# A change to a kernel

A Trainium2 kernel in raw Bass. Each change is traced through the code before it is run; then its result is given, and at the end why.

## The inputs

From the reference program:

~~~python
kernel_name = 'mk_hybrid_d1_jaxref_r4_ea9ce1'
~~~

The reference program's inputs, by name, type and shape:

~~~text
L0_attn_a_x: float32 [4, 1024, 512]
L0_attn_a_in_proj_w: float32 [2192, 512]
L0_attn_a_conv_w: float32 [1152, 4]
L0_attn_a_conv_b: float32 [1152]
L0_attn_a_dt_bias: float32 [16]
L0_attn_a_A_log: float32 [16]
L0_attn_a_D: float32 [16]
L0_attn_a_norm_w: float32 [1024]
L0_attn_a_out_proj_w: float32 [512, 1024]
L0_attn_b_in_proj_w: float32 [512, 2368]
L0_attn_b_conv_w: float32 [1280, 4]
L0_attn_b_conv_b: float32 [1280]
L0_attn_b_A_log: float32 [64]
L0_attn_b_D: float32 [64]
L0_attn_b_dt_bias: float32 [64]
L0_attn_b_norm_w: float32 [1024]
L0_attn_b_out_proj_w: float32 [1024, 512]
L0_ffn_in_gamma: float32 [512]
L0_ffn_in_beta: float32 [512]
L0_ffn_agg_w: float32 [512, 512]
L0_ffn_agg_b: float32 [512]
L0_ffn_pn_gamma: float32 [512]
L0_ffn_pn_beta: float32 [512]
L0_ffn_d1_w: float32 [512, 2048]
L0_ffn_d1_b: float32 [2048]
L0_ffn_d2_w: float32 [2048, 512]
L0_ffn_d2_b: float32 [512]
L0_ffn_bc_w: float32 [512, 512]
L0_ffn_bc_b: float32 [512]
L0_ffn_gate_w: float32 [512, 512]
L0_ffn_gate_b: float32 [512]
L0_ffn_out_gamma: float32 [512]
L0_ffn_out_beta: float32 [512]
~~~

## The kernel

This version passes the check below. Parts that the changes do not touch are left out, as marked.

~~~python
from contextlib import ExitStack
import concourse.bass as bass
from concourse import mybir
F32 = mybir.dt.float32
F32R = mybir.dt.float32r
BF16 = mybir.dt.bfloat16
ALU = mybir.AluOpType
ACT = mybir.ActivationFunctionType
P = 128
DM = 512
KD = DM // P
E = 1024
KE = E // P
BATCH, SEQ = 4, 1024
TOK = BATCH * SEQ
# ... lines 16 to 18 left out
TAPS = 4
# ... lines 20 to 40 left out
class Mixer:
    def __init__(self, tag, heads, head_dim, state, eps, gate_scale, conv_scale, gate_first):
        self.tag, self.H, self.HP, self.N = tag, heads, head_dim, state
        self.eps, self.gate_scale, self.conv_scale, self.gate_first = eps, gate_scale, conv_scale, gate_first
# ... lines 45 to 48 left out
        self.blocks = [(E + b * P, P) for b in range(KE + 2 * state // P)]
        self.dt_col = 2 * E + 2 * state
# ... lines 51 to 60 left out
def build_constants(nc, ctx, ffn):
# ... lines 62 to 85 left out
    with nc.Block() as block:
        @block.scalar
        def _(act):
            with nc.allow_non_contiguous_dma(reason="small vectors"):
                for name, dst in c["ffn"].items():
                    if name != "d1_b":
                        act.dma_start(dst[:], ffn[name].rearrange("(k p) -> p k", p=P)).then_inc(c["ffn_loaded"], 16)
# ... lines 93 to 97 left out
        def _(pool):
            k = [0]
            def step(ins):
                ins.then_inc(made, 1)
# ... lines 102 to 128 left out
        def _(dve):
# ... lines 130 to 142 left out
def mixer_phase(nc, cfg, c, mem, psum, x_src, x_dst, w):
    H, HP, N, NS = cfg.H, cfg.HP, cfg.N, cfg.slots
    NB = len(cfg.blocks)
    NSET, R = cfg.sets, cfg.rows
    FOLD = 2 * N == P
    PADDED = HP < 32
# ... lines 149 to 154 left out
    with ctx:
        def sb(name, shape, dt=F32):
            return ctx.enter_context(nc.sbuf_tensor(f"{cfg.tag}_{name}", shape, dt))
        signals = []
        def sig(name):
            signals.append(ctx.enter_context(nc.semaphore(f"{cfg.tag}_{name}")))
            return signals[-1]
        w_in = sb("w_in", [P, KD, cfg.proj])
        w_out = sb("w_out", [P, KE, DM])
        conv_w = sb("conv_w", [P, NB, TAPS])
        conv_b = sb("conv_b", [P, NB])
        norm_w = sb("norm_w", [P, KE])
        dt_bias = sb("dt_bias", [P, H])
        a_log = sb("a_log", [P, H])
        a_low, a_high = sb("a_low", [P, H]), sb("a_high", [P, H])
        d_skip = sb("d_skip", [P, H])
        x_in = sb("x_in", [P, 2, DM])
# ... lines 172 to 179 left out
        xs = sb("xs", [P, KE, SUP])
        bcs = sb("bcs", [P, 2, SUP])
        z_raw = sb("z_raw", [P, KE, SUP])
        zs = sb("zs", [P, KE, SUP])
        raw, sp_e = sb("raw", [P, 2, H]), sb("sp_e", [P, 2, H])
        dt = sb("dt", [P, 2, H])
        a_step = sb("a_step", [P, 2, H])
        aa = sb("aa", [P, 2, NS, 4, 8])
        xt = sb("xt", [P, 2, E])
        bt = sb("bt", [P, 2, N])
        xdt = sb("xdt", [P, 2, H // 2, 48]) if PADDED else sb("xdt", [P, 2, H, HP])
        cs3 = sb("cs3", [P, 3, 2, H])
        e3 = sb("e3", [P, 3, 2, H])
# ... lines 193 to 196 left out
        y1 = sb("y1", [P, E])
        skip = sb("skip", [P, E])
        xw = sb("xw", [P, E])
        state = sb("state", [P, E // 2]) if FOLD else sb("state", [P, E])
        e_fold = sb("e_fold", [P, 2, H // 2]) if FOLD else None
        yz = sb("yz", [P, KE, P])
        sq = sb("sq", [P, KE, P])
        rs = sb("rs", [P, P])
        rv, rr, rt = sb("rv", [P, 1]), sb("rr", [P, 1]), sb("rt", [P, 1])
# ... lines 206 to 212 stand in the diff
        res_loaded = [sig("res_loaded0"), sig("res_loaded1")]
        stored = [sig("stored0"), sig("stored1")]
        v_chain = sig("v_chain")
        a_chain = sig("a_chain")
        var_ready = sig("var_ready")
        r0_ready = sig("r0_ready")
        xn_ready = sig("xn_ready")
        work_full = sig("work_full")
# ... lines 221 to 263 left out
        blocks = [f"blk{b}" for b in range(NB)]
        fill0, fill1 = spread(["dt"] + blocks, NS), spread(["z1", "z2"], NS)
        b_and_g = ["BG"] if FOLD else ["BT", "GT"]
        def state_steps(j):
            return [f"state{j}"] if FOLD else [f"state{j}a", f"state{j}b"]
# ... lines 269 to 297 left out
        pro_steps = ["xnT0", "xnT1", "dt"] + blocks + ["z0", "z1", "z2", "sums", "small0"]
# ... lines 299 to 311 left out
        FIRST = len(pro_steps)
        LOOP = FIRST + len(first_uses)
        LAST = LOOP + (NSUP - 2) * len(loop_uses)
        def prologue():
            return Section(pro_steps, 0, 0, None, 0, 1, None)
        def first():
            return Section(first_uses, FIRST, FIRST % 2, 0, 1, 2, (pro_steps[-2:], None, 0))
# ... lines 319 to 330 left out
        def freed(eng, name, i, n):
# ... lines 332 to 358 left out
            elif name[:5] == "state":
# ... lines 360 to 363 left out
                eng.wait_ge(rv_ready, FREE + i * 2 + (name == "rt0"))
            elif name in ("out0", "pout"):
                eng.wait_ge(out_done, FREE + i * 2 + (name == "out0"))
            else:
                raise ValueError(name)
        with nc.Block() as block:
            @block.sync
            def _(sp):
# ... lines 372 to 391 stand in the diff
                def load_res(i, j):
                    sp.wait_ge(stored[j], STORED + 16 * i)
                    sp.dma_start(x_res[:, j, :], tile_src[2 * i + j]).then_inc(res_loaded[j], 16)
                def store(i, j):
                    sp.wait_ge(out_done, FREE + 2 * i + j + 1)
                    sp.dma_start(tile_dst[2 * i + j], x_res[:, j, :]).then_inc(stored[j], 16)
                def step(i, m, prev, nxt):
                    if m is not None:
                        load_x(m)
# ... lines 401 to 406 left out
                load_x(1)
                load_res(0, 0)
                step(0, 2, None, 1)
                with sp.Fori(0, NSUP - 3) as r:
# ... lines 411 to 414 left out
                for s in stored:
                    sp.wait_ge(s, STORED + 16 * NSUP)
            @block.tensor
            def _(pe):
                def project(dst, col, m):
                    for k in range(KD):
                        mm = nc.tensor.matmul(dst, w_in[:, k, col:col + m], xnT[:, k, :],
# ... lines 422 to 428 left out
                def use(name, sec):
# ... lines 430 to 442 left out
                    elif name == "dt":
                        pe.wait_ge(xnT_ready, FREE + 2 * n + 2)
                        for j in range(2):
                            for k in range(KD):
                                mm = nc.tensor.matmul(bank[:, j * H:(j + 1) * H], xnT[:, k, j * P:(j + 1) * P],
                                                      w_in[:, k, cfg.dt_col:cfg.dt_col + H],
                                                      start=(k == 0), stop=(k == KD - 1))
                    elif name[:3] == "blk":
                        col, m = cfg.blocks[int(name[3:])]
                        mm = project(bank[0:m, 0:SUP], col, m)
# ... lines 453 to 469 left out
                    elif name == "sums":
                        pe.wait_ge(aa_ready, n + 1)
                        for k, tri in enumerate((tri_le, tri_gt, ones)):
                            mm = nc.tensor.matmul(bank[:, k * 2 * H:(k + 1) * 2 * H], tri[:],
# ... lines 474 to 478 left out
                    elif name[:5] == "small":
# ... lines 480 to 486 left out
                    elif name[:4] == "yoff":
                        j, q = int(name[4]), "ab".index(name[5])
                        pe.wait_ge(state_ready, FREE + 2 * (2 * i + j))
                        if FOLD:
                            c_half = bcs[N:P, 0, j * P:(j + 1) * P] if q else bcs[0:N, 1, j * P:(j + 1) * P]
                            mm = nc.tensor.matmul(bank[:, :], c_half, state[q * N:(q + 1) * N, :], start=True, stop=True)
                        else:
                            mm = nc.tensor.matmul(bank[:, :], bcs[0:N, 1, j * P:(j + 1) * P],
                                                  state[0:N, q * 512:(q + 1) * 512], start=True, stop=True)
                    elif name[:5] == "state":
# ... lines 497 to 506 left out
                    elif name in ("rs0", "prs"):
                        pe.wait_ge(sq_done, FREE + 2 * (2 * i + (name == "rs0")))
                        for b in range(KE):
# ... lines 510 to 515 left out
                    else:
                        pe.wait_ge(yz_done, FREE + 2 * (2 * i + (name == "out0")))
                        for k in range(KE):
                            mm = nc.tensor.matmul(bank[:, :], yz[:, k, :], w_out[:, k, :],
                                                  start=(k == 0), stop=(k == KE - 1))
# ... lines 521 to 537 left out
                def ydiag_slot(tile, j, s):
                    pe.wait_ge(m_ready, FREE + tile * NS + s + 1)
                    if PADDED:
                        for odd in range(2):
                            for q in range(4):
                                mm = nc.tensor.matmul(ybank[32 * q:32 * q + 32, s * P:(s + 1) * P],
                                                      xdt[:, j, 4 * s + q, 16 * odd:16 * odd + 32],
                                                      decay[:, slot_buffer(j, s), 2 * q + odd, :],
                                                      start=False, stop=True, skip_group_check=True)
                    else:
                        for b in range(4):
                            for q in range(2):
                                mm = nc.tensor.matmul(ybank[64 * q:64 * q + 64, (4 * s + b) * P:(4 * s + b + 1) * P],
                                                      xdt[:, j, 8 * s + 2 * b + q, :],
# ... lines 552 to 554 left out
                def ident_add(tile):
                    pe.wait_ge(y1x_ready, FREE + tile + 1)
                    pe.wait_ge(yz_done, FREE + 2 * tile)
                    if not cfg.gate_first:
                        pe.wait_ge(sq_done, FREE + 2 * tile)
                    for b in range(KE):
# ... lines 561 to 564 left out
                def run(sec, steps):
                    for name in steps:
                        if is_use(name):
                            use(name, sec)
                        elif name[:5] == "ident":
                            ident_add(2 * sec.i + int(name[5]))
                        else:
                            kind, s = name.split(".")
                            j = int(kind[-1])
                            if kind[:3] == "seg":
                                seg_pair(2 * sec.i + j, int(s))
                            else:
                                if s == "0":
# ... lines 578 to 586 stand in the diff
                run(last_but_one(), schedule(True, True))
                run(last(), schedule(True, False))
                run(epilogue(), epi_steps)
            @block.scalar
            def _(act):
                steps = Steps()
                def link(ins):
                    ins.then_inc(a_chain, 1)
                    act.wait_ge(a_chain, steps.next())
                def norm_rsqrt(m):
                    act.wait_ge(var_ready, m + 1)
                    link(nc.scalar.activation(ln_r[:], ln_v[:], ACT.Ln))
                    nc.scalar.activation(ln_r[:], ln_r[:], ACT.Exp, scale=-0.5).then_inc(r0_ready, 1)
# ... lines 600 to 608 left out
                def block_copy(sec, b):
                    m = cfg.blocks[b][1]
# ... lines 611 to 615 left out
                    nc.scalar.activation(cv[0:m, b, :], bank[0:m, 0:SUP], ACT.Identity, bias=conv_b[0:m, b:b + 1],
                                         scale=conv_w[0:m, b, TAPS - 1:TAPS]).then_inc(tap_ready, 1)
# ... lines 618 to 622 left out
                def silus(sec):
# ... lines 624 to 626 left out
                    nc.scalar.activation(xs[:], cv[:, 0:KE, :], ACT.Silu).then_inc(silu_done, 1)
                    act.wait_ge(y1_ready, FREE + 4 * n)
                    if FOLD:
                        nc.scalar.activation(bcs[:, 0, :], cv[:, KE, :], ACT.Silu)
                        nc.scalar.activation(bcs[0:N, 1, :], cv[N:P, KE, :], ACT.Silu).then_inc(silu_done, 1)
                    else:
                        nc.scalar.activation(bcs[:], cv[:, KE:NB, :], ACT.Silu).then_inc(silu_done, 1)
                def gate_silu(i):
                    act.wait_ge(yz_done, FREE + 4 * i)
                    nc.scalar.activation(zs[:], z_raw[:], ACT.Silu, scale=cfg.gate_scale
# ... lines 637 to 662 left out
                def square(tile):
                    for half in range(2):
# ... lines 665 to 668 left out
                        src = yz[:, cols, :] if cfg.gate_first else \
                            ybank[:, half * 512:(half + 1) * 512].rearrange("p (b t) -> p b t", b=4)
                        nc.scalar.activation(sq[:, cols, :], src, ACT.Square).then_inc(sq_done, 1)
# ... lines 672 to 684 left out
                def supertile(sec, prev, nxt):
# ... lines 686 to 714 left out
                    for p in range(NP):
# ... lines 716 to 718 left out
                            slot_exp(sec, 1, 2 * p + 2)
                            slot_exp(sec, 1, 2 * p + 3)
                        if p == 0 and sec.ln is not None:
                            norm_rsqrt(sec.ln)
                        if nxt:
                            fills(sec, fill1[2 * p + 1])
                    if nxt:
                        sums_exp(sec.n)
# ... lines 727 to 740 stand in the diff
                for b in range(NB):
                    block_copy(sec, b)
                for k in range(3):
                    z_copy(sec, f"z{k}")
                norm_rsqrt(1)
                sums_exp(0)
                silus(sec)
                supertile(first(), False, True)
# ... lines 749 to 760 left out
            def _(dve):
                steps = Steps()
                def link(ins):
                    ins.then_inc(v_chain, 1)
                    dve.wait_ge(v_chain, steps.next())
                def norm_stats(n):
                    dve.wait_ge(x_loaded, 16 * n + 16)
                    nc.vector.bn_stats(stats[:, 0, :], x_in[:, 0, :])
                    link(nc.vector.bn_stats(stats[:, 1, :], x_in[:, 1, :]))
                    nc.vector.memset(carrier[:], 0.0)
                    nc.vector.bn_aggr(mv[:, 0, :], stats[:, 0, :])
                    link(nc.vector.bn_aggr(mv[:, 1, :], stats[:, 1, :]))
                    nc.vector.tensor_scalar(ln_v[:], mv[:, :, 1], LN_EPS, None, ALU.add).then_inc(var_ready, 1)
                def norm_apply(n):
                    dve.wait_ge(r0_ready, n + 1)
                    newton_rsqrt(dve, nc, link, ln_r[:], ln_v[:], ln_t[:])
                    dve.wait_ge(xnT_ready, FREE + 2 * n)
                    for j in range(2):
                        nc.vector.tensor_scalar(xn[:, j, :], x_in[:, j, :], mv[:, j, 0:1], ln_r[:, j:j + 1],
                                                ALU.subtract, ALU.mult).then_inc(xn_ready, 1)
                def dt_raw(sec):
                    dve.wait_ge(work_full, sec.full("dt"))
                    nc.vector.tensor_tensor(raw[:], sec.bank("dt")[:, 0:2 * H].rearrange("p (j h) -> p j h", j=2),
                                            dt_bias[:].unsqueeze(1).to_broadcast([P, 2, H]), ALU.add
# ... lines 785 to 788 left out
                def dt_finish(sec):
# ... lines 790 to 792 left out
                    link(nc.vector.tensor_tensor(a_step[:], dt[:], a_low[:].unsqueeze(1).to_broadcast([P, 2, H]),
                                                 ALU.mult))
                    link(nc.vector.tensor_scalar(a_step[:], a_step[:], -1.0, FLOOR, ALU.mult, ALU.max))
                    link(nc.vector.tensor_tensor(a_step[:], a_step[:], a_high[:].unsqueeze(1).to_broadcast([P, 2, H]),
                                                 ALU.mult))
                def conv_blocks(sec, group):
                    dve.wait_ge(tap_ready, FREE + sec.n * NB + group[-1] + 1)
                    for t in range(HALO):
                        for b in group:
                            m = cfg.blocks[b][1]
                            ins = nc.vector.scalar_tensor_tensor(
                                out=cv[0:m, b, :], in0=pre[0:m, b, t:t + SUP], scalar=conv_w[0:m, b, t:t + 1],
                                in1=cv[0:m, b, :], op0=ALU.mult, op1=ALU.add)
                            if t == HALO - 1:
                                ins.then_inc(conv_done, 1)
                            else:
                                ins.then_inc(v_chain, 1)
# ... lines 810 to 823 left out
                def next_decays(sec):
                    n = sec.n
                    dve.wait_ge(hilo_ready, FREE + 2 * n)
                    steps4 = a_step[:].rearrange("p j (g e) -> p (j g) e", e=8).unsqueeze(2).to_broadcast(
# ... lines 828 to 832 left out
                def make_xdt(sec, j):
# ... lines 834 to 838 left out
                    if PADDED:
                        xt4 = xt[:, j, :].rearrange("p (h o q) -> p h o q", o=2, q=HP)
                        dt4 = dt[:, j, :].rearrange("p (h o) -> p h o", o=2)
                        for odd in range(2):
                            ins = nc.vector.tensor_tensor(xdt[:, j, :, 32 * odd:32 * odd + HP], xt4[:, :, odd, :],
                                                          dt4[:, :, odd:odd + 1].to_broadcast([P, H // 2, HP]),
                                                          ALU.mult)
                        ins.then_inc(xdt_done, 1)
                    else:
                        nc.vector.tensor_tensor(xdt[:, j], xt[:, j, :].rearrange("p (h q) -> p h q", h=H),
                                                dt[:, j, :].unsqueeze(2).to_broadcast([P, H, HP]), ALU.mult
                                                ).then_inc(xdt_done, 1)
                def sums(sec):
                    dve.wait_ge(work_full, sec.full("sums"))
                    dve.wait_ge(e3_ready, FREE + sec.n)
                    nc.vector.tensor_copy(cs3[:].rearrange("p a j h -> p (a j h)"), sec.bank("sums")[:, 0:6 * H]
                                          ).then_inc(cs3_ready, 1)
                def masked_gt(sec):
# ... lines 857 to 860 left out
                    nc.vector.tensor_tensor(gt[:], sec.bank(b_and_g[-1])[:, GCOL:GCOL + 2 * P].rearrange("p (j l) -> p j l", j=2),
                                            tri_le[:].unsqueeze(1).to_broadcast([P, 2, P]), ALU.mult
                                            ).then_inc(gt_ready, 1)
                def small_sums(sec, j):
                    dve.wait_ge(work_full, sec.full(f"small{j}"))
                    sums_of = sec.bank(f"small{j}")[0:R, 0:NSET * P]
# ... lines 867 to 871 left out
                def exponent_sides(tile):
# ... lines 873 to 880 left out
                    nc.vector.tensor_tensor(c["rhs"][0][0:R], l_side[0:R, 0].unsqueeze(1).to_broadcast([R, 8, P]),
                                            c["of_head"][0:R].unsqueeze(2).to_broadcast([R, 8, P]), ALU.mult
                                            ).then_inc(rhs_ready[0], 1)
                def from_state(sec, j):
                    tile = 2 * sec.i + j
                    for q in range(2):
# ... lines 887 to 893 left out
                        hh = H // 2
                        nc.vector.tensor_tensor(y1[:, q * 512:(q + 1) * 512].rearrange("p (h q) -> p h q", h=hh),
                                                sec.bank(name)[:, :].rearrange("p (h q) -> p h q", h=hh),
                                                e3[:, 0, j, q * hh:(q + 1) * hh].unsqueeze(2).to_broadcast([P, hh, HP]),
                                                ALU.mult).then_inc(y1_ready, 1)
                def slot_mult(sec, j, s):
# ... lines 900 to 904 left out
                    nc.vector.tensor_tensor(d, d, gt[:, j].unsqueeze(1).to_broadcast([P, 8, P]), ALU.mult
                                            ).then_inc(m_ready, 1)
                def state_add(sec, j):
                    tile = 2 * sec.i + j
                    dve.wait_ge(dec_done, FREE + tile + 1)
                    if FOLD:
                        dve.wait_ge(work_full, sec.full(f"state{j}"))
                        nc.vector.tensor_tensor(state[:], state[:], sec.bank(f"state{j}")[:, :], ALU.add
                                                ).then_inc(state_ready, 2)
                        return
                    for q in range(2):
                        name = f"state{j}" + "ab"[q]
                        dve.wait_ge(work_full, sec.full(name))
                        half = state[0:N, q * 512:(q + 1) * 512]
# ... lines 919 to 933 left out
                def rms_var(sec, name):
                    dve.wait_ge(work_full, sec.full(name))
                    nc.vector.tensor_scalar(rv[:], sec.bank(name)[:, 0:1], 1.0 / E, cfg.eps, ALU.mult, ALU.add
# ... lines 937 to 946 left out
                def supertile(sec, prev, nxt):
# ... lines 948 to 992 left out
                    for p in range(NP):
# ... lines 994 to 996 left out
                        if p == 0 and sec.ln is not None:
                            norm_stats(sec.ln)
                        if p == min(1, NP - 1) and sec.ln is not None:
                            norm_apply(sec.ln)
                    if nxt:
                        sums(sec)
                        small_sums(sec, 0)
                    state_add(sec, 1)
                    gate(sec, 1)
                    if nxt:
                        exponent_sides(2 * sec.n)
# ... lines 1008 to 1033 stand in the diff
                    conv_blocks(sec, list(range(b, min(b + 2, NB))))
                next_decays(sec)
                keep_column(sec)
                halo(sec)
                norm_stats(1)
                norm_apply(1)
# ... lines 1040 to 1045 stand in the diff
                with dve.Fori(0, NSUP - 3) as r:
                    steps.section(r * per + base)
                    supertile(body(r), True, True)
                    assert steps.n == per, (steps.n, per)
                steps.section((NSUP - 3) * per + base)
                supertile(last_but_one(), True, True)
                supertile(last(), True, False)
                sec = epilogue()
                square_sums(sec, "prs")
# ... lines 1055 to 1058 left out
            def _(pool):
                def second_rhs(tile):
                    pool.wait_ge(l_side_ready, tile + 1)
                    nc.gpsimd.tensor_tensor(c["rhs"][1][:], l_side[:, 1].unsqueeze(1).to_broadcast([P, 8, P]),
                                            c["of_head"][:].unsqueeze(2).to_broadcast([P, 8, P]), ALU.mult
                                            ).then_inc(rhs_ready[1], 1)
                def tile_steps(i, j):
# ... lines 1066 to 1069 left out
                    if j == 0:
                        pool.wait_ge(kcol_ready, i + 1)
                        nc.gpsimd.tensor_tensor(e3[:, 0:3:2, 0, :], e3[:, 0:3:2, 0, :],
                                                kcol[:].unsqueeze(2).to_broadcast([P, 2, H]), ALU.mult
                                                ).then_inc(kept, 1)
                        pool.wait_ge(kept, FREE + i + 1)
                        if FOLD:
                            pool.wait_ge(dec_done, FREE + tile)
                            for q in range(2):
                                rows, heads = slice(q * N, (q + 1) * N), slice(q * H // 2, (q + 1) * H // 2)
                                one = ones[rows, 0:H].rearrange("p (j h) -> p j h", j=2)
                                ins = nc.gpsimd.tensor_tensor(e_fold[rows], e3[rows, 2, :, heads], one, ALU.mult)
                            ins.then_inc(folded, 1)
                            pool.wait_ge(folded, FREE + i + 1)
                    pool.wait_ge(xt_ready, FREE + 4 * i + 2 * j + 2)
                    nc.gpsimd.tensor_tensor(skip[:].rearrange("p (h q) -> p h q", h=H),
                                            xt[:, j, :].rearrange("p (h q) -> p h q", h=H),
                                            d_skip[:].unsqueeze(2).to_broadcast([P, H, HP]), ALU.mult
# ... lines 1088 to 1093 left out
                    if PADDED:
                        xw4 = xw[:].rearrange("p (h o q) -> p h o q", o=2, q=HP)
                        e4 = e3[:, 1, j, :].rearrange("p (h o) -> p h o", o=2)
                        for odd in range(2):
                            ins = nc.gpsimd.tensor_tensor(xw4[:, :, odd, :], xdt[:, j, :, 32 * odd:32 * odd + HP],
                                                          e4[:, :, odd:odd + 1].to_broadcast([P, H // 2, HP]), ALU.mult)
                        ins.then_inc(xw_ready, 1)
                    else:
                        nc.gpsimd.tensor_tensor(xw[:].rearrange("p (h q) -> p h q", h=H), xdt[:, j],
                                                e3[:, 1, j, :].unsqueeze(2).to_broadcast([P, H, HP]), ALU.mult
                                                ).then_inc(xw_ready, 1)
                    pool.wait_ge(xw_ready, FREE + tile + 1)
                    by_head = state[:].rearrange("p (h q) -> p h q", q=HP)
                    decays = e_fold[:, j, :] if FOLD else e3[:, 2, j, :]
                    nc.gpsimd.tensor_tensor(by_head, by_head,
                                            decays.unsqueeze(2).to_broadcast([P, H // 2 if FOLD else H, HP]), ALU.mult
# ... lines 1110 to 1116 stand in the diff
        clear_signals(nc, signals)
def ffn_phase(nc, tag, c, psum, x_src, x_dst, w):
    K_STEPS, HID = 4, 2048
    KH = HID // P
    COLS = 32
    NQ = P // COLS
    MB = KH // NQ
    NT = 4
    GT = NT * P
    GROUPS = TOK // GT
    AHEAD = 3
    RAW = 2
    PLACES = ("mean", "var", "d1", "hid", "d2", "col")
    PRODUCTS = [(1, 3, 2, 1, 2, 1), (0, 1, 1, 1, 2, 1), (0, 1, 1, 1, 2, 1), (1, 3, 2, 1, 2, 1)]
    TILES = {"mean": (0,), "var": (1, 2), "d1": (3,)}
    assert GROUPS == 2 * BATCH and AHEAD < K_STEPS and sum(map(sum, PRODUCTS)) == RAW * KD * KD
    EPS = 1e-6
    ident = c["ident"]
    src_t = x_src.rearrange("(g t p) d -> g p t d", p=P, t=NT)
    dst_t = x_dst.rearrange("(g t p) d -> g p t d", p=P, t=NT)
    ctx = ExitStack()
    with ctx:
        def sb(name, shape, dt=F32):
            return ctx.enter_context(nc.sbuf_tensor(f"{tag}_{name}", shape, dt))
        signals = []
        def sig(name):
            signals.append(ctx.enter_context(nc.semaphore(f"{tag}_{name}")))
            return signals[-1]
# ... lines 1145 to 1149 left out
        x_in, x_res0 = [sb(f"x_in{k}", [P, NT, DM]) for k in range(2)], sb("x_res", [P, NT, DM])
# ... lines 1151 to 1182 left out
        x_loaded = [sig("x_loaded0"), sig("x_loaded1")]
# ... lines 1184 to 1194 left out
        msg_ready = sig("msg_ready")
        stats_ready, shift_ready = sig("stats_ready"), sig("shift_ready")
        x1_ready, x1T_full, x1T_ready = sig("x1_ready"), sig("x1T_full"), sig("x1T_ready")
        gate_full, gate_taken, raw_ready = sig("gate_full"), sig("gate_taken"), sig("raw_ready")
        o_ready, o_full = sig("o_ready"), sig("o_full")
        stats2_ready, r_out_ready = sig("stats2_ready"), sig("r_out_ready")
        res_beta, tq_ready, done = sig("res_beta"), sig("tq_ready"), sig("done")
        with nc.Block() as block:
# ... lines 1203 to 1210 stand in the diff
                        sp.wait_ge(stored[n % 2], 16 * (n // 2))
                    elif n == 1:
                        sp.wait_ge(delta_full, K_STEPS + 2)
                    sp.dma_start(x_res[n % 2][:], src_t[n]).then_inc(res_loaded[n % 2], 16)
                def store(n):
                    sp.wait_ge(done, NT * (n + 1))
                    sp.dma_start(dst_t[n], x_res[n % 2][:]).then_inc(stored[n % 2], 16)
                sp.dma_start(last[:], x_src.rearrange("(b s) d -> b s d", b=BATCH)[:, SEQ - 1, :]
                             ).then_inc(last_loaded, 16)
                sp.dma_start(agg_w[:], w["agg_w"].rearrange("(k p) n -> p k n", p=P)).then_inc(w_agg, 16)
                load_x(0)
                sp.dma_start(d1_w[:], w["d1_w"].rearrange("(k p) n -> p k n", p=P)).then_inc(w_d1, 16)
                sp.dma_start(gate_w[:], w["gate_w"].rearrange("(k p) n -> p k n", p=P)).then_inc(w_gate, 16)
                sp.dma_start(d2_w[:], w["d2_w"].rearrange("(k p) n -> p k n", p=P)).then_inc(w_d2, 16)
                load_x(1)
                sp.dma_start(bc_w[:], w["bc_w"].rearrange("(k p) n -> p k n", p=P)).then_inc(w_bc, 16)
                for dst, name in ((gamma_row, "out_gamma"), (beta_row, "out_beta")):
# ... lines 1228 to 1243 stand in the diff
            def _(pe):
                def prepare(n, t):
                    pe.wait_ge(x1_ready, NT * n + t + 1)
                    if NT * n + t >= 2:
                        pe.wait_ge(x1T_ready, NT * n + t - 1)
                    for k in range(KD):
                        mm = nc.tensor.transpose(work[t % 2][:, k * P:(k + 1) * P], x1[:, t, k * P:(k + 1) * P],
                                                 ident[:])
                    mm.then_inc(x1T_full, 1)
# ... lines 1253 to 1263 left out
                def beside(step, place):
                    if 1 <= step < AHEAD:
                        for t in TILES.get(place, ()):
                            prepare(step, t)
                    for _ in range(PRODUCTS[step][PLACES.index(place)]):
# ... lines 1269 to 1283 left out
                def to_columns(count):
                    pe.wait_ge(delta_ready, count)
                    for m in range(KD):
                        mm = nc.tensor.matmul(col_ps[:, m * BATCH:(m + 1) * BATCH], delta_rows[:, m * P:(m + 1) * P],
                                              batch_of[:], start=True, stop=True)
                    mm.then_inc(col_full, 1)
                pe.wait_ge(rows_ready, 1)
                for k in range(KD):
# ... lines 1292 to 1299 stand in the diff
                to_columns(1)
                for step in range(K_STEPS):
                    pe.wait_ge(th_ready, step + 1)
                    for k in range(KD):
# ... lines 1304 to 1309 stand in the diff
                    for k in range(KD):
                        mm = nc.tensor.matmul(var_ps, c["mean_w"][:], sq[:, k, :], start=(k == 0), stop=(k == KD - 1))
                    mm.then_inc(var_full, 1)
                    beside(step, "var")
                    pe.wait_ge(t_ready, step + 2)
                    if step == 0:
                        pe.wait_ge(w_d1, 16)
                    for k in range(KD):
# ... lines 1318 to 1338 left out
                    beside(step, "col")
# ... lines 1340 to 1343 left out
                for n in range(GROUPS):
                    nx, ah = n + RAW, n + AHEAD
                    if nx < GROUPS:
                        logits(nx, 0)
                        logits(nx, 1)
                    for t in range(NT):
                        back(n, t)
                        if ah < GROUPS:
                            prepare(ah, t)
                    if nx < GROUPS:
                        logits(nx, 2)
                        logits(nx, 3)
            @block.scalar
            def _(act):
                def norm(n, t):
                    if t == 0:
                        act.wait_ge(shift_ready, n + 1)
                        if n >= 1:
# ... lines 1362 to 1367 stand in the diff
                        act.wait_ge(o_full, NT)
                    nc.scalar.copy(x1T[n][:, :, t * P:(t + 1) * P], work[t % 2][:, :].rearrange("p (k q) -> p k q", k=KD)
                                   ).then_inc(x1T_ready, 1)
                def sigmoid(n, m):
                    act.wait_ge(gate_full, KD * n + m + 1)
                    if m == 0 and n == GROUPS - 1:
                        act.wait_ge(o_full, NT)
                    nc.scalar.activation(gate[n][:, m, :], ybank[:, (m % 2) * 512:(m % 2 + 1) * 512], ACT.Sigmoid,
# ... lines 1376 to 1407 left out
                for n in range(GROUPS):
                    nx, ah = n + RAW, n + AHEAD
                    if nx < GROUPS:
# ... lines 1411 to 1414 left out
                    if ah < GROUPS:
                        for t in range(NT):
                            x1T_copy(ah, t)
                    if nx < GROUPS:
                        sigmoid(nx, 2)
                        sigmoid(nx, 3)
                    if ah + 1 < GROUPS:
# ... lines 1422 to 1424 left out
            def _(dve):
                count = [0]
                def link(ins):
                    count[0] += 1
                    ins.then_inc(v_chain, 1)
                    dve.wait_ge(v_chain, count[0])
                def over_k(vec):
                    return vec[:].unsqueeze(1).to_broadcast([P, KD, BATCH])
                def over_b(vec, blocks=KD):
                    return vec[:].unsqueeze(2).to_broadcast([P, blocks, BATCH])
                def normalise_last(k, eps):
# ... lines 1436 to 1439 left out
                    ins = nc.vector.tensor_scalar(last[:], last[:], l_mv[:, 0:1], l_r[:], ALU.subtract, ALU.mult)
                    if k:
                        ins.then_inc(rows_ready, 1)
                    else:
                        link(ins)
                def statistics(n):
                    dve.wait_ge(x_loaded[n % 2], 16 * (n // 2 + 1))
                    for t in range(NT):
                        ins = nc.vector.bn_stats(stats[:, t, :], x_in[n % 2][:, t, :])
                    return ins
                def aggregate(n):
                    if n >= 1:
                        dve.wait_ge(shift_ready, n)
                    nc.vector.memset(carrier[:], 0.0)
                    for t in range(NT):
                        ins = nc.vector.bn_aggr(mv[:, t, :], stats[:, t, :])
                    ins.then_inc(stats_ready, 1)
# ... lines 1457 to 1464 left out
                def back_statistics(n):
                    for t in range(NT):
                        dve.wait_ge(o_full, NT * n + t + 1)
                        ins = nc.vector.bn_stats(stats2[:, t, :], o_ps[t])
                    link(ins)
                    nc.vector.memset(carrier[:], 0.0)
                    for t in range(NT):
                        ins = nc.vector.bn_aggr(mv2[:, t, :], stats2[:, t, :])
                    ins.then_inc(stats2_ready, 1)
# ... lines 1474 to 1483 left out
                    xr = x_res[n % 2][:, t, :]
                    nc.vector.scalar_tensor_tensor(out=xr, in0=tq[:, t, :], scalar=r_out[:, t:t + 1], in1=xr,
                                                   op0=ALU.mult, op1=ALU.add).then_inc(done, 1)
                t4 = tt[:, :, 0:BATCH]
                nc.vector.memset(tt[:], 0.0)
                nc.vector.memset(hid[:], 0.0)
                link(nc.vector.tensor_reduce(batch_of[:], ident[:].rearrange("p (q c) -> p c q", c=COLS)[:, 0:BATCH, :],
                                             mybir.AxisListType.X, ALU.add))
# ... lines 1492 to 1504 stand in the diff
                nc.vector.tensor_tensor(th[:], col3, over_b(agg_b), ALU.add).then_inc(th_ready, 1)
                for step in range(K_STEPS):
                    ahead = step + 1
                    dve.wait_ge(mean_full, step + 1)
                    dve.wait_ge(th_ready, step + 1)
                    link(nc.vector.scalar_tensor_tensor(out=cen[:], in0=mean_ps.unsqueeze(1).to_broadcast(
                        [P, KD, BATCH]), scalar=-1.0, in1=th[:], op0=ALU.mult, op1=ALU.add))
                    nc.vector.tensor_tensor(sq[:], cen[:], cen[:], ALU.mult).then_inc(sq_ready, 1)
# ... lines 1513 to 1518 left out
                    if ahead <= AHEAD:
                        counted = statistics(ahead)
                    dve.wait_ge(hid_rows_full, step + 1)
                    nc.vector.tensor_copy(hid_rows[:], hid_rows_ps).then_inc(hid_rows_ready, 1)
                    if ahead <= AHEAD:
                        link(counted)
# ... lines 1525 to 1528 left out
                    if ahead <= AHEAD:
                        aggregate(ahead)
# ... lines 1531 to 1543 left out
                for n in range(GROUPS):
# ... lines 1545 to 1552 left out
                    if ah < GROUPS:
                        link(statistics(ah))
                        aggregate(ah)
# ... lines 1556 to 1559 left out
                for t in range(NT):
                    centre(GROUPS - 1, t)
                for t in range(NT):
                    finish(GROUPS - 1, t)
            @block.gpsimd
            def _(pool):
                count = [0]
                def link(ins):
                    count[0] += 1
                    ins.then_inc(p_chain, 1)
                    pool.wait_ge(p_chain, count[0])
                def in_scale(n):
                    pool.wait_ge(stats_ready, n + 1)
                    if n >= 1:
                        pool.wait_ge(x1_ready, NT * n)
# ... lines 1575 to 1602 left out
                for n in range(GROUPS):
                    ah = n + AHEAD + 1
                    if ah < GROUPS:
                        in_scale(ah)
                    out_scale(n)
                    if n >= 1 and n + 1 < GROUPS:
# ... lines 1609 to 1611 left out
def build(nc, out, **a):
# ... lines 1613 to 1615 left out
    mixer_a = Mixer("a", heads=16, head_dim=64, state=64, eps=1e-6, gate_scale=1.0, conv_scale=1.0, gate_first=True)
    mixer_b = Mixer("b", heads=64, head_dim=16, state=128, eps=1e-5, gate_scale=0.25, conv_scale=0.5,
# ... lines 1618 to 1621 left out
    with ExitStack() as ctx:
# ... lines 1623 to 1629 left out
        for k, stage in enumerate(STAGES):
            src, dst = route[k], route[k + 1]
            if stage == "A":
                mixer_phase(nc, mixer_a, c, None, psum, src, dst, part("L0_attn_a_"))
            elif stage == "B":
                mixer_phase(nc, mixer_b, c, None, psum, src, dst, part("L0_attn_b_"))
            else:
                ffn_phase(nc, f"f{k}", c, psum, src, dst, part("L0_ffn_"))
# ... lines 1638 to 1657 left out
~~~

## The check

Each version is built for the chip and then run in the instruction-level simulator with its race detector on. The run must end, and the outputs must be finite and agree with the reference within bounds. A version can fail by a data race, a semaphore race, a deadlock, NaN or inf, wrong values, a read of memory that it has not written, or a refusal by the build. The simulator fills memory that was never written with NaN and refuses most reads of bytes that still belong to an earlier tile.

## Change 1, to the kernel above

~~~diff
--- before.py
+++ after.py
@@ -206,7 +206,9 @@
         kcol = sb("kcol", [P, 1])
         carrier = sb("carrier", [P, 1])
         work, seg, ybank = psum["work"], psum["seg"], psum["y"]
-        weights = sig("weights")
+        xbc_loaded, z_loaded, out_loaded = sig("xbc_loaded"), sig("z_loaded"), sig("out_loaded")
+        small_loaded = sig("small_loaded")
+        w_out_ready = sig("w_out_ready")
         setup_v = sig("setup_v")
         setup_a = sig("setup_a")
         x_loaded = sig("x_loaded")
@@ -372,20 +374,10 @@
                 for s in stored:
                     sp.sem_inc(s, STORED)
                 sp.dma_start(x_in[:], xs_src[0]).then_inc(x_loaded, 16)
-                n_w = [0]
-                def load(dst, src):
-                    sp.dma_start(dst, src).then_inc(weights, 16)
-                    n_w[0] += 16
-                load(w_in[:], w["in_proj"].rearrange("(t p) n -> p t n", p=P))
-                with nc.allow_non_contiguous_dma(reason="small vectors"):
-                    for b, (col, m) in enumerate(cfg.blocks):
-                        load(conv_w[0:m, b, :], w["conv_w"][col - E:col - E + m, :])
-                        load(conv_b[0:m, b:b + 1], w["conv_b"][col - E:col - E + m].rearrange("(p a) -> p a", a=1))
-                    load(norm_w[:], w["norm_w"].rearrange("(k p) -> p k", p=P))
-                for dst, name in ((dt_bias, "dt_bias"), (a_log, "A_log"), (d_skip, "D")):
-                    load(dst[:], w[name].rearrange("(a h) -> a h", a=1).to_broadcast([P, H]))
-                load(w_out[:], w["out_proj"].rearrange("(k p) n -> p k n", p=P))
-                cfg.weight_count = n_w[0]
+                w_cols = w["in_proj"].rearrange("(t p) n -> p t n", p=P)
+                sp.dma_start(w_in[:, :, E:], w_cols[:, :, E:]).then_inc(xbc_loaded, 16)
+                sp.dma_start(w_in[:, :, 0:E], w_cols[:, :, 0:E]).then_inc(z_loaded, 16)
+                sp.dma_start(w_out[:], w["out_proj"].rearrange("(k p) n -> p k n", p=P)).then_inc(out_loaded, 16)
                 def load_x(m):
                     sp.wait_ge(xn_ready, FREE + 2 * m)
                     sp.dma_start(x_in[:], xs_src[m]).then_inc(x_loaded, 16)
@@ -578,9 +570,11 @@
                                     pe.wait_ge(xdt_done, FREE + 2 * sec.i + j + 1)
                                 ydiag_slot(2 * sec.i + j, j, int(s))
                 pe.sem_inc(ydiag_done, FREE + 2)
-                pe.wait_ge(weights, cfg.weight_count)
-                pe.wait_ge(setup_v, 3)
-                run(prologue(), pro_steps)
+                pe.wait_ge(xbc_loaded, 16)
+                run(prologue(), pro_steps[:-5])
+                pe.wait_ge(z_loaded, 16)
+                run(prologue(), pro_steps[-5:])
+                pe.wait_ge(w_out_ready, 1)
                 run(first(), schedule(False, True))
                 with pe.Fori(0, NSUP - 3) as r:
                     run(body(r), schedule(True, True))
@@ -727,14 +721,20 @@
                         silus(sec)
                 for s in (xnT_ready, tap_ready, z_ready, silu_done, xt_ready, bt_ready, exp_done, sq_done, e3_ready):
                     act.sem_inc(s, FREE)
+                with nc.allow_non_contiguous_dma(reason="small vectors"):
+                    for dst, name in ((dt_bias, "dt_bias"), (a_log, "A_log"), (d_skip, "D")):
+                        act.dma_start(dst[:], w[name].rearrange("(a h) -> a h", a=1).to_broadcast([P, H])
+                                      ).then_inc(small_loaded, 16)
+                    act.dma_start(conv_w[:], w["conv_w"].rearrange("(b p) t -> p b t", p=P)).then_inc(small_loaded, 16)
+                    act.dma_start(conv_b[:], w["conv_b"].rearrange("(b p) -> p b", p=P)).then_inc(small_loaded, 16)
+                    act.dma_start(norm_w[:], w["norm_w"].rearrange("(k p) -> p k", p=P)).then_inc(small_loaded, 16)
                 nc.scalar.preload_act_table_set(EXP_LN_TABLE)
-                act.wait_ge(weights, cfg.weight_count)
+                sec = prologue()
+                norm_rsqrt(0)
                 act.wait_ge(setup_v, 1)
                 nc.scalar.activation(a_low[:], a_low[:], ACT.Exp)
                 nc.scalar.activation(a_high[:], a_high[:], ACT.Exp).then_inc(setup_a, 1)
-                act.wait_ge(setup_v, 3)
-                sec = prologue()
-                norm_rsqrt(0)
+                act.wait_ge(setup_v, 2)
                 xnT_copy(sec, 0)
                 xnT_copy(sec, 1)
                 softplus(sec)
@@ -1008,26 +1008,24 @@
                 for s in (xn_ready, raw_ready, conv_done, halo_done, xdt_done, hilo_ready, y1_ready, state_ready,
                           yz_done, out_done, rs_ready, rv_ready, m_ready):
                     dve.sem_inc(s, FREE)
-                dve.wait_ge(weights, cfg.weight_count)
+                sec = prologue()
+                norm_stats(0)
+                norm_apply(0)
                 nc.vector.memset(aa[:], 0.0)
-                nc.vector.memset(state[:], 0.0)
-                nc.vector.memset(xdt[:], 0.0)
                 nc.vector.memset(pre[:, :, 0:HALO], 0.0)
+                dve.wait_ge(small_loaded, 16 * 6)
                 link(nc.vector.tensor_scalar(a_low[:], a_log[:], 44.0, None, ALU.min))
                 link(nc.vector.tensor_tensor(a_high[:], a_log[:], a_low[:], ALU.subtract))
                 nc.vector.tensor_scalar(a_high[:], a_high[:], 80.0, None, ALU.min).then_inc(setup_v, 1)
                 if cfg.conv_scale != 1.0:
-                    for b, (_, m) in enumerate(cfg.blocks):
-                        nc.vector.tensor_scalar(conv_w[0:m, b, :], conv_w[0:m, b, :], cfg.conv_scale, None, ALU.mult)
-                for k in range(KE):
-                    ins = nc.vector.tensor_scalar(w_out[:, k, :], w_out[:, k, :], norm_w[:, k:k + 1], None, ALU.mult)
-                ins.then_inc(setup_v, 1)
+                    nc.vector.tensor_scalar(conv_w[:], conv_w[:], cfg.conv_scale, None, ALU.mult).then_inc(setup_v, 1)
+                else:
+                    dve.sem_inc(setup_v, 1)
+                nc.vector.memset(state[:], 0.0)
+                nc.vector.memset(xdt[:], 0.0)
+                dve.wait_ge(setup_v, 2)
                 dve.wait_ge(setup_a, 1)
-                dve.sem_inc(setup_v, 1)
                 dve.sem_inc(y1_added, FREE)
-                sec = prologue()
-                norm_stats(0)
-                norm_apply(0)
                 dt_raw(sec)
                 dt_finish(sec)
                 for b in range(0, NB, 2):
@@ -1040,6 +1038,10 @@
                 sums(sec)
                 small_sums(sec, 0)
                 exponent_sides(0)
+                dve.wait_ge(out_loaded, 16)
+                for k in range(KE):
+                    ins = nc.vector.tensor_scalar(w_out[:, k, :], w_out[:, k, :], norm_w[:, k:k + 1], None, ALU.mult)
+                ins.then_inc(w_out_ready, 1)
                 supertile(first(), False, True)
                 base = steps.section(0)
                 per = 2 + 3 + 3 + 2 + 2 * NB + 2 * 4
@@ -1110,7 +1112,7 @@
                                             ).then_inc(dec_done, 1)
                 for s in (skip_done, y1x_ready, dec_done, kept, xw_ready, folded):
                     pool.sem_inc(s, FREE)
-                pool.wait_ge(weights, cfg.weight_count)
+                pool.wait_ge(small_loaded, 16 * 6)
                 with pool.Fori(0, NSUP) as i:
                     tile_steps(i, 0)
                     tile_steps(i, 1)
@@ -1203,8 +1205,6 @@
             @block.sync
             def _(sp):
                 def load_x(n):
-                    if n >= 2:
-                        sp.wait_ge(x1_ready, NT * (n - 1))
                     sp.dma_start(x_in[n % 2][:], src_t[n]).then_inc(x_loaded[n % 2], 16)
                 def load_res(n):
                     if n >= 2:
@@ -1228,16 +1228,11 @@
                     sp.dma_start(dst[:], w[name].rearrange("(a d) -> a d", a=1).to_broadcast([P, DM])
                                  ).then_inc(rows_loaded, 16)
                 load_res(0)
-                load_x(2)
-                load_x(3)
                 load_res(1)
-                load_x(4)
                 for n in range(GROUPS):
                     store(n)
                     if n + 2 < GROUPS:
                         load_res(n + 2)
-                    if n + 5 < GROUPS:
-                        load_x(n + 5)
                 for s in stored:
                     sp.wait_ge(s, 16 * (GROUPS // 2))
             @block.tensor
@@ -1292,8 +1287,6 @@
                     mm = nc.tensor.matmul(col_ps[:, k * BATCH:(k + 1) * BATCH], last[:, k * P:(k + 1) * P],
                                           ident[0:BATCH, 0:BATCH], start=True, stop=True)
                 mm.then_inc(lastT_full, 1)
-                for t in range(NT):
-                    prepare(0, t)
                 pe.wait_ge(t_ready, 1)
                 pe.wait_ge(w_agg, 16)
                 row_product(agg_w)
@@ -1304,6 +1297,8 @@
                         mm = nc.tensor.matmul(mean_ps, c["mean_w"][:], th[:, k, :], start=(k == 0), stop=(k == KD - 1))
                     mm.then_inc(mean_full, 1)
                     if step == 0:
+                        for t in range(NT):
+                            prepare(0, t)
                         pe.wait_ge(w_gate, 16)
                     beside(step, "mean")
                     pe.wait_ge(sq_ready, step + 1)
@@ -1362,6 +1357,9 @@
                             act.wait_ge(x1T_full, NT * n)
                     nc.scalar.activation(x1[:, t, :], x_in[n % 2][:, t, :], ACT.Identity, bias=shift[:, t:t + 1],
                                          scale=r_in[:, t:t + 1]).then_inc(x1_ready, 1)
+                    if t == NT - 1 and n + 2 < GROUPS:
+                        act.wait_ge(x1_ready, NT * (n + 1))
+                        act.dma_start(x_in[n % 2][:], src_t[n + 2]).then_inc(x_loaded[n % 2], 16)
                 def x1T_copy(n, t):
                     act.wait_ge(x1T_full, NT * n + t + 1)
                     if t == 0 and n == GROUPS - 1:
@@ -1492,13 +1490,14 @@
                 dve.wait_ge(last_loaded, 16)
                 normalise_last(0, LN_EPS)
                 normalise_last(1, EPS)
-                link(statistics(0))
-                aggregate(0)
+                counted = statistics(0)
                 dve.wait_ge(lastT_full, 1)
                 dve.wait_ge(c["ffn_loaded"], c["ffn_count"])
                 col3 = col_ps.rearrange("p (k b) -> p k b", k=KD)
                 link(nc.vector.tensor_tensor(t4, col3, over_b(in_gamma), ALU.mult))
                 nc.vector.tensor_tensor(t4, t4, over_b(in_beta), ALU.add).then_inc(t_ready, 1)
+                link(counted)
+                aggregate(0)
                 dve.wait_ge(delta_full, 1)
                 nc.vector.tensor_copy(delta_rows[:], delta_ps).then_inc(delta_ready, 1)
                 dve.wait_ge(col_full, 1)
~~~

### Trace

1. The diff, hunk by hunk.
- Mixer semaphores: `weights` becomes `xbc_loaded`, `z_loaded`, `out_loaded`, `small_loaded`, `w_out_ready`.
- Mixer SP: `w_in` arrives as two column ranges, then `w_out`; the small vectors leave this queue.
- Mixer PE: waits `xbc_loaded`, runs `pro_steps[:-5]`, waits `z_loaded`, runs the last five, waits `w_out_ready`.
- Mixer ACT: six small DMAs on `small_loaded`; `norm_rsqrt(0)` moves up; the `setup_v` waits become 1 and 2.
- Mixer DVE prologue: norms first, `setup_v` rebuilt, memsets of `state` and `xdt` later. `w_out` scaling moves before `supertile(first())`.
- Mixer Pool: waits `small_loaded` 96.
- FFN SP: `load_x(2..7)` and its guard go.
- FFN PE: `prepare(0, t)` moves into step 0.
- FFN ACT: `norm` issues the load of `x_in` for n+2.
- FFN DVE: `link(statistics(0))` splits into `counted` and a later `link(counted)`; `aggregate(0)` moves after `t_ready`.

2. Mixer weight loads. Blocks are `(E + b * P, P)` for b below NB, with NB = 8+1 = 9 (state 64) or 8+2 = 10 (state 128). So `col - E` = 128b and m = 128, and `"(b p) t -> p b t"` gives the same bytes as the old per-block loads. Three row vectors plus conv_w, conv_b and norm_w make 6 DMAs, so 96 is the full total. Because the wait asks for the whole total, no partial completion can meet it. Closed.

3. `w_in` halves. Blocks start at column E and `dt_col = 2*E + 2*state` is above E, so `xbc_loaded` covers dt and the blocks. The last five names of `pro_steps` are z0, z1, z2, sums, small0, and z columns below E need `z_loaded`, which is waited for before them. Closed.

4. `w_out`. DVE waits `out_loaded`, having waited `small_loaded` 96 for `norm_w`, and the eighth product increments `w_out_ready`. PE waits for that before `first()`. Does PE hold anything back that DVE needs first? `sums(sec)` and `small_sums(sec, 0)` need only prologue uses, which PE runs before the wait. Closed.

5. Late memsets of `state` and `xdt`. PE's `yoff` at i = 0, j = 0 waits `state_ready >= FREE`, which the early `sem_inc` gives. PE is nevertheless behind `w_out_ready`, carried by a DVE instruction later than both memsets in a strict FIFO queue. Pool's first `state` multiply follows its wait `kcol_ready, i + 1`; `keep_column(sec)` is called after the memsets, but its body is left out. No fault is shown.

6. `setup_v` in mixer A, `conv_scale=1.0`. The a_high `tensor_scalar` carries `.then_inc(setup_v, 1)` and is followed directly by `dve.sem_inc(setup_v, 1)`. ACT does `act.wait_ge(setup_v, 1)` and then reads a_high. The Trainium skill's PSUM page says that a sequencer semaphore op waits only for dispatch of earlier engine work, not for its completion. On that reading the standalone increment can bring setup_v to 1 with a_high unfinished. The old code had no such standalone increment before ACT's wait of 1: its `sem_inc` stood behind `dve.wait_ge(setup_a, 1)`. This stays open as a possible early fault, depending on how the standalone increment is lowered. Mixer B puts its second increment on the conv_w multiply and has no such gap.

7. FFN loads on ACT. `norm(n, 3)` waits `x1_ready >= 4(n+1)` before reloading `x_in[n % 2]`, so ACT's four reads are finished. DVE's `statistics(n)` read the same buffer; `norm` waits `shift_ready >= n+1`, downstream of `stats_ready`, so that read is over as well. n = 0 loads 2, n = 3 loads 5, n = 5 loads 7, and n = 6 loads nothing. `x_loaded[0]` gets groups 0, 2, 4, 6, reaching 64, and the wait for group 6 is 16·4 = 64. The load for n+2 is issued only after group n's full count was consumed. Closed.

8. FFN PE move. `prepare(0, 0)` now waits `x1_ready >= 1` after `mean_full` in step 0. That mean needs th, from delta and col. DVE does `aggregate(0)` before `dve.wait_ge(delta_full, 1)`, and PE's `row_product(agg_w)` needs only `t_ready` and `w_agg`, so these printed waits do not form a cycle. The rest of ACT's prologue is left out.

9. FFN DVE, the split link. `link` does `count[0] += 1`, `ins.then_inc(v_chain, 1)`, then `dve.wait_ge(v_chain, count[0])`. Let count be c before the changed lines. `counted = statistics(0)` emits four `bn_stats` and returns the last. Next comes `link(nc.vector.tensor_tensor(t4, col3, over_b(in_gamma), ALU.mult))`, which sets count to c+1 and emits a wait for v_chain >= c+1. Then the add reads and writes t4. Only afterwards does `link(counted)` attach an increment to the earlier `bn_stats`, with a wait for c+2.

10. Does attaching it late delay the increment? No: it belongs to that instruction and fires at its completion. At run time v_chain is c; the fourth `bn_stats` completes and makes it c+1; the multiply, later in the FIFO, would make it c+2. The wait after the multiply asks for c+1, which the `bn_stats` has already supplied. The add can therefore start while the multiply's t4 writes are in flight.

11. Is something else ordering multiply and add? The waits on `lastT_full` and `ffn_loaded` stand before the multiply, and nothing stands between it and the add except the defeated wait. The Trainium skill's Vector engine page says that DRAIN does not make a same-engine read after write safe. The add reads t4 (`tt[:, :, 0:BATCH]`), which the multiply writes, and overwrites it too, so both accesses are unordered.

12. Does the older use of `counted` have this flaw? Within a step, the printed lines between `statistics(ahead)` and `link(counted)` are a wait on `hid_rows_full` and a `tensor_copy` that increments `hid_rows_ready`. No `link` intervenes, so its numbering agrees with execution order. The new placement alone puts a linked instruction between. The later wait for c+2 does cover both, but it comes after the add was issued.

13. Weighing. Step 9's fault is independent of DMA timing: the one-short wait never covers the multiply. It should appear as a data race on `tt` between two Vector instructions in the FFN phase. Step 6 is a possible semaphore race in mixer A, less certain because it depends on the standalone increment. The increments in step 9 come from one FIFO engine in fixed order, so the unordered memory access is the natural report. The forecast is a data race.

Verdict before the run: it fails with a data race (chance of passing: 8 in 100).

### Result

The version failed with a semaphore race.

~~~text
SemaphoreRace: Activation (I-1535) waits for semaphore $108 a_setup_v >= 1, which can be met by DVE (I-2116) (incremented it to 1) and also by DVE (I-2117) (incremented it to 2): on hardware the wait may pass after either.
~~~

## Trying a fix

Step 6 found this: I-2116 is the a_high `tensor_scalar`, I-2117 the standalone `sem_inc`, and I-1535 ACT's wait for 1. The second increment must be ordered after the first, so a DVE wait goes between them. Step 9's misnumbered `link(counted)` is mended too, by moving it before the multiply.

~~~diff
--- before.py
+++ after.py
@@ -1018,4 +1018,5 @@
                 link(nc.vector.tensor_tensor(a_high[:], a_log[:], a_low[:], ALU.subtract))
                 nc.vector.tensor_scalar(a_high[:], a_high[:], 80.0, None, ALU.min).then_inc(setup_v, 1)
+                dve.wait_ge(setup_v, 1)
                 if cfg.conv_scale != 1.0:
                     nc.vector.tensor_scalar(conv_w[:], conv_w[:], cfg.conv_scale, None, ALU.mult).then_inc(setup_v, 1)
@@ -1494,8 +1495,8 @@
                 dve.wait_ge(lastT_full, 1)
                 dve.wait_ge(c["ffn_loaded"], c["ffn_count"])
+                link(counted)
                 col3 = col_ps.rearrange("p (k b) -> p k b", k=KD)
                 link(nc.vector.tensor_tensor(t4, col3, over_b(in_gamma), ALU.mult))
                 nc.vector.tensor_tensor(t4, t4, over_b(in_beta), ALU.add).then_inc(t_ready, 1)
-                link(counted)
                 aggregate(0)
                 dve.wait_ge(delta_full, 1)
~~~

DVE now raises `setup_v` to 2 only after the a_high write has completed, in both mixers, and the totals stay 2. In the FFN the `bn_stats` takes the first `v_chain` number and the multiply the next, so each wait covers its own instruction. Neither wait depends on another engine. The remaining risk is a further fault in the moved FFN loads or `prepare(0, t)`, whose ACT partners are partly left out. Chance of passing: 82 in 100.

The patched version passed the check.

The pass confirms that mixer A's reported race is gone; the FFN hunk was not tested alone, so its need is not proven by a run, and the patched version was not run on a chip. The patch cures the fault. In mixer B the new wait adds more order than needed: the `conv_w` multiply now waits for the clamp, though both increments come from one FIFO engine. `aggregate(0)` keeps its later place.

## Why change 1 failed

The deciding rule: an increment that a wait does not count, but that could meet it in place of a counted one, is safe only if it is ordered after that wait or after the increments the wait counted. The Trainium skill's PSUM page says that a sequencer semaphore op waits for the dispatch of earlier engine work, not its completion.

Before the change the first two increments sat on DVE engine instructions, and the standalone one stood behind `dve.wait_ge(setup_a, 1)`, which ACT satisfies only after its own wait. On a chip, ACT's `Exp` on `a_high` could run beside the unfinished clamp.

The trace in hindsight. Step 13 went wrong. Step 6 had the reported pair, yet step 13 called it "less certain because it depends on the standalone increment" and ranked the FFN fault first. The PSUM page cited in step 6 settles that point: `dve.sem_inc(setup_v, 1)` directly after the clamp, against a wait of 1, was enough to forecast a semaphore race in mixer A.

Step 13 also never asked which phase is met first. The full order `STAGES` is not printed, but the run reported mixer A.

Steps 9 to 11 hold as a second fault by the code. The patched version closes it by placing `link(counted)` before the multiply. No run had that fault without the first one, so whether the checker would report it, and under what name, is not shown.

To carry over. When a change leaves a standalone `sem_inc` after an engine instruction that increments the same semaphore, check every wait for the lower value: either increment can meet it unless the second is ordered after that wait, as it was before the change, or after the completion of the first, as in the patch.
